# A change to a kernel

A Trainium2 kernel in raw Bass. Each change is traced through the code before it is run; then its result is given, and at the end why.

## The inputs

From the reference program:

~~~python
kernel_name = 'mk_decoder_postln_d4_seqx_r4_2c54ce'
~~~

The reference program's inputs, by name, type and shape:

~~~text
x: float32 [8, 256, 256]
ctx_1024: float32 [8, 120, 256]
fside_SxS2_0: float32 [256, 120]
mask_BxSxS2_ik1: int32 [8, 256, 120]
mask_BxS2_if0: int32 [8, 120]
L0_attn_Wq: float32 [256, 256]
L0_attn_bq: float32 [256]
L0_attn_Wk: float32 [256, 256]
L0_attn_bk: float32 [256]
L0_attn_Wv: float32 [256, 256]
L0_attn_bv: float32 [256]
L0_attn_Wo: float32 [256, 256]
L0_attn_bo: float32 [256]
L0_xattn_Wq: float32 [256, 256]
L0_xattn_bq: float32 [256]
L0_xattn_Wk: float32 [256, 256]
L0_xattn_bk: float32 [256]
L0_xattn_Wv: float32 [256, 256]
L0_xattn_bv: float32 [256]
L0_ffn_Wg: float32 [256, 8]
L0_ffn_W_in: float32 [8, 256, 1024]
L0_ffn_W_out: float32 [8, 512, 256]
L1_attn_w_lqkv: float32 [128, 384]
L1_attn_b_lqkv: float32 [384]
L1_attn_w_gqkv: float32 [128, 384]
L1_attn_b_gqkv: float32 [384]
L1_attn_w_comp: float32 [1024, 256]
L1_attn_b_comp: float32 [256]
L1_attn_w_lproj: float32 [128, 128]
L1_attn_b_lproj: float32 [128]
L1_attn_w_gproj: float32 [128, 128]
L1_attn_b_gproj: float32 [128]
L1_attn_w_gate: float32 [256, 2]
L1_attn_b_gate: float32 [2]
L1_xattn_WQ: float32 [16, 256, 16]
L1_xattn_WK: float32 [16, 256, 16]
L1_xattn_WV: float32 [16, 256, 16]
L1_xattn_WO: float32 [256, 256]
L1_ffn_weight: float32 [256, 256]
L1_ffn_bias: float32 [256]
L2_attn_proj_w: float32 [256, 768]
L2_attn_proj_b: float32 [768]
L2_attn_filter_time: float32 [2, 1, 512, 256]
L2_xattn_Wq: float32 [256, 256]
L2_xattn_bq: float32 [256]
L2_xattn_Wk: float32 [256, 256]
L2_xattn_bk: float32 [256]
L2_xattn_Wv: float32 [256, 256]
L2_xattn_bv: float32 [256]
L2_xattn_random_weights: float32 [256, 256]
L2_xattn_random_bias: float32 [256]
L2_ffn_router_W: float32 [256, 15]
L2_ffn_router_b: float32 [15]
L2_ffn_sW1: float32 [256, 256]
L2_ffn_sb1: float32 [256]
L2_ffn_sW2: float32 [256, 256]
L2_ffn_sb2: float32 [256]
L2_ffn_eW1: float32 [15, 256, 256]
L2_ffn_eb1: float32 [15, 256]
L2_ffn_eW2: float32 [15, 256, 256]
L2_ffn_eb2: float32 [15, 256]
L3_attn_Wq: float32 [256, 256]
L3_attn_bq: float32 [256]
L3_attn_Wk: float32 [256, 256]
L3_attn_bk: float32 [256]
L3_attn_Wv: float32 [256, 2048]
L3_attn_bv: float32 [2048]
L3_attn_gamma: float32 [256]
L3_attn_beta: float32 [256]
L3_xattn_Wq: float32 [256, 256]
L3_xattn_Wk: float32 [256, 256]
L3_xattn_Wv: float32 [256, 256]
L3_xattn_gq: float32 [16]
L3_xattn_bq: float32 [16]
L3_xattn_gk: float32 [16]
L3_xattn_bk: float32 [16]
L3_xattn_Wp: float32 [256, 256]
L3_xattn_bp: float32 [256]
L3_ffn_wqkv: float32 [2, 256, 1536]
L3_ffn_q_scale: float32 [2, 64]
L3_ffn_k_scale: float32 [2, 64]
L3_ffn_wo: float32 [2, 512, 256]
L3_ffn_ln_g: float32 [2, 256]
L3_ffn_ln_b: float32 [2, 256]
L3_ffn_w1: float32 [2, 256, 1364]
L3_ffn_b1: float32 [2, 1364]
L3_ffn_w2: float32 [2, 682, 256]
L3_ffn_b2: float32 [2, 256]
~~~

## The kernel

This version passes the check below. Parts that the changes do not touch are left out, as marked.

~~~python
from contextlib import ExitStack, contextmanager
import numpy as np
import concourse.bass as bass
from concourse import mybir
F32 = mybir.dt.float32
BF16 = mybir.dt.bfloat16
I32 = mybir.dt.int32
U32 = mybir.dt.uint32
ALU = mybir.AluOpType
ACT = mybir.ActivationFunctionType
AX = mybir.AxisListType
P = 128
B, L, D = 8, 256, 256
LC = 120
T = B * L
TILES = T // P
GROUP = 2 * L
GROUPS = T // GROUP
GT = GROUP // P
GC = 2 * LC
KT = D // P
LN_EPS = 1e-5
MASKED = -1e30
class Names:
    pass
def signals_of_even_turns(sem):
    S = Names()
    S.x_copied = S.q_stored = sem("x_copied_or_q_stored")
    S.max_done = S.k_normed = sem("max_done_or_k_normed")
    S.probs_done = S.scalar_step = sem("probs_done_or_scalar_step")
    S.out_done = S.x_in_used = sem("out_done_or_x_in_used")
    S.out_stored = S.q_squared = sem("out_stored_or_q_squared")
    S.y_done = S.gate_stored = sem("y_done_or_gate_stored")
    S.residual_done = S.blank_done = sem("residual_done_or_blank_done")
    S.var_done = sem("var_done")
    S.rstd_done = sem("rstd_done")
    S.xT_done = sem("xT_done")
    S.vector_step = S.mu_done = sem("vector_step_or_mu_done")
    S.pool_step = sem("pool_step")
    S.aux_done = S.v_done = sem("aux_done_or_v_done")
    S.aux_stored = S.probsT_done = sem("aux_stored_or_probsT_done")
    S.hid_done = S.slots_loaded_0 = sem("hid_done_or_slots_loaded_0")
    S.hid_stored = S.slots_loaded_1 = sem("hid_stored_or_slots_loaded_1")
    S.x_normed = sem("x_normed")
    S.xT_stored = sem("xT_stored")
# ... lines 46 to 52 stand in the diff
    S.shareT_done = S.oT_done = sem("shareT_done_or_oT_done")
    S.shareT_stored = S.oT_stored = sem("shareT_stored_or_oT_stored")
    S.row_turned = S.outT_stored = sem("row_turned_or_outT_stored")
    S.row_stored = S.out_turned = sem("row_stored_or_out_turned")
    S.inner_done = S.pair0_stored = sem("inner_done_or_pair0_stored")
    S.inner_stored = S.pair1_stored = sem("inner_stored_or_pair1_stored")
    S.back_summed = S.side_added = sem("back_summed_or_side_added")
    S.mid_stored = S.q_done = sem("mid_stored_or_q_done")
    S.mid_turned = S.k_done = sem("mid_turned_or_k_done")
    S.back_loaded_0 = S.sums_done = sem("back_loaded_0_or_sums_done")
    S.back_loaded_1 = S.k_squared = sem("back_loaded_1_or_k_squared")
    S.back_loaded_2 = S.q_summed = sem("back_loaded_2_or_q_summed")
    S.back_loaded_3 = S.k_summed = sem("back_loaded_3_or_k_summed")
    S.row_loaded_0 = S.rq_done = sem("row_loaded_0_or_rq_done")
    S.row_loaded_1 = S.rk_done = sem("row_loaded_1_or_rk_done")
    S.row_loaded_2 = S.q_rotated = sem("row_loaded_2_or_q_rotated")
    S.row_loaded_3 = S.gate_done = sem("row_loaded_3_or_gate_done")
    S.row_loaded_4 = S.xc_stored = sem("row_loaded_4_or_xc_stored")
    S.row_loaded_5 = S.sq_stored = sem("row_loaded_5_or_sq_stored")
    S.row_loaded_6 = S.spread_done = sem("row_loaded_6_or_spread_done")
    S.row_loaded_7 = S.root_done = sem("row_loaded_7_or_root_done")
    S.bias_loaded_0 = S.inverse_done = sem("bias_loaded_0_or_inverse_done")
    S.bias_loaded_1 = S.xc_scaled = sem("bias_loaded_1_or_xc_scaled")
    S.bias_loaded_2 = S.xn_stored = sem("bias_loaded_2_or_xn_stored")
    S.bias_loaded_3 = S.bias_added = sem("bias_loaded_3_or_bias_added")
    S.bias_loaded_4 = sem("bias_loaded_4")
    S.bias_loaded_5 = sem("bias_loaded_5")
    return S, [S.x_copied, S.bias_loaded_5], 52
def signals_of_odd_turns(sem):
    S = Names()
    S.qk_done = S.oT_stored = sem("odd_qk_done_or_oT_stored")
    S.q_stored = S.gk_done = sem("odd_q_stored_or_gk_done")
    S.k_stored = sem("odd_k_stored")
    S.v_done = sem("odd_v_done")
    S.v_stored = sem("odd_v_stored")
    S.scores_done = sem("odd_scores_done")
    S.max_done = S.gk_stored = sem("odd_max_done_or_gk_stored")
    S.probs_done = sem("odd_probs_done")
    S.probsT_done = sem("odd_probsT_done")
    S.probsT_stored = S.hid_done = sem("odd_probsT_stored_or_hid_done")
    S.out_done = sem("odd_out_done")
    S.y_done = sem("odd_y_done")
    S.residual_done = sem("odd_residual_done")
    S.var_done = S.k_normed = sem("odd_var_done_or_k_normed")
    S.rstd_done = S.q_squared = sem("odd_rstd_done_or_q_squared")
    S.xT_done = sem("odd_xT_done")
    S.vector_step = sem("odd_vector_step")
    S.scalar_step = S.back0_stored = sem("odd_scalar_step_or_back0_stored")
    S.pool_step = S.gv_done = sem("odd_pool_step_or_gv_done")
    S.aux_done = S.oT_done = sem("odd_aux_done_or_oT_done")
    S.aux_stored = S.gv_stored = sem("odd_aux_stored_or_gv_stored")
    S.hid_stored = S.back1_stored = sem("odd_hid_stored_or_back1_stored")
    S.x_normed = S.k_squared = sem("odd_x_normed_or_k_squared")
    S.side_added = sem("odd_side_added")
    S.xT_stored = sem("odd_xT_stored")
    S.q_done = S.cg_done = sem("odd_q_done_or_cg_done")
    S.k_done = S.cg_stored = sem("odd_k_done_or_cg_stored")
    S.q_rotated = S.pre_stats = sem("odd_q_rotated_or_pre_stats")
    S.q_turned = S.pre_mean = sem("odd_q_turned_or_pre_mean")
    S.stats_done = S.q_summed = sem("odd_stats_done_or_q_summed")
    S.mean_done = S.k_summed = sem("odd_mean_done_or_k_summed")
    S.y_added = S.rq_done = sem("odd_y_added_or_rq_done")
    S.sums_done = S.rk_done = sem("odd_sums_done_or_rk_done")
    S.spread_done = S.k_straight = sem("odd_spread_done_or_k_straight")
    S.root_done = S.k_turned = sem("odd_root_done_or_k_turned")
    S.inverse_done = sem("odd_inverse_done")
    S.xc_scaled = sem("odd_xc_scaled")
    S.xn_stored = sem("odd_xn_stored")
    S.gelu_done = sem("odd_gelu_done")
    S.bias_added = sem("odd_bias_added")
    S.k_rounded = sem("odd_k_rounded")
    S.gate_stored = sem("odd_gate_stored")
    S.zeros_done = sem("odd_zeros_done")
    S.mid_stored = sem("odd_mid_stored")
    S.mid_turned = sem("odd_mid_turned")
    S.masks_done = S.pre_var = sem("odd_masks_done_or_pre_var")
    S.tables_done = S.pre_rstd = sem("odd_tables_done_or_pre_rstd")
    S.first_stored = S.pre_normed = sem("odd_first_stored_or_pre_normed")
    S.back_loaded_0 = S.out_stored = sem("odd_back_loaded_0_or_out_stored")
    S.back_loaded_1 = S.outT_stored = sem("odd_back_loaded_1_or_outT_stored")
    S.back_loaded_2 = S.out_turned = sem("odd_back_loaded_2_or_out_turned")
    S.back_loaded_3 = S.pair0_stored = sem("odd_back_loaded_3_or_pair0_stored")
    S.slots_loaded_0 = S.pair1_stored = sem("odd_slots_loaded_0_or_pair1_stored")
    S.slots_loaded_1 = S.mu_done = sem("odd_slots_loaded_1_or_mu_done")
    S.slots_loaded_2 = S.xc_stored = sem("odd_slots_loaded_2_or_xc_stored")
    S.row_loaded_0 = S.sq_stored = sem("odd_row_loaded_0_or_sq_stored")
    S.row_loaded_1 = sem("odd_row_loaded_1")
    S.row_loaded_2 = sem("odd_row_loaded_2")
    S.row_loaded_3 = sem("odd_row_loaded_3")
    S.row_loaded_4 = sem("odd_row_loaded_4")
    S.row_loaded_5 = sem("odd_row_loaded_5")
    S.row_loaded_6 = sem("odd_row_loaded_6")
    S.row_loaded_7 = sem("odd_row_loaded_7")
    S.bias_loaded_0 = sem("odd_bias_loaded_0")
    S.bias_loaded_1 = sem("odd_bias_loaded_1")
    S.bias_loaded_2 = sem("odd_bias_loaded_2")
    S.bias_loaded_3 = sem("odd_bias_loaded_3")
    S.bias_loaded_4 = sem("odd_bias_loaded_4")
    S.bias_loaded_5 = sem("odd_bias_loaded_5")
    S.gate_done = sem("odd_gate_done")
    return S, [S.qk_done, S.gate_done], 70
SPEC = {
# ... lines 155 to 167 left out
    8: [("w1", 32, 256), ("w2", 32, 256), ("b1", 1, 32), ("b2", 1, 256), ("sb2", 1, 256), ("wr", 2, 16),
# ... lines 169 to 173 left out
    11: [("wqkv", 4, 1536), ("wo", 8, 256), ("w1", 4, 1536), ("b1", 2, 12), ("w2", 12, 256),
# ... lines 175 to 183 left out
    at, out = PLACE[stage], {}
# ... lines 185 to 191 left out
    def __init__(self, K, at=0):
        self.K, self.at = K, at
# ... lines 194 to 216 left out
    K.S = K.signals[K.turns % 2]
def start_weights(sp, K, stage):
    at = PLACE[stage]
# ... lines 220 to 226 left out
def load_weights(nc, K, stage, first=lambda sp: None):
# ... lines 228 to 253 left out
def signals_of_features(S):
# ... lines 255 to 262 left out
    N.max_done = S.slots_loaded_2
# ... lines 264 to 284 left out
    N.xT_stored = S.zeros_done
# ... lines 286 to 292 left out
        at, left = 0, list(parts)
# ... lines 294 to 317 left out
        K.S = programs[0][1]
# ... lines 319 to 327 left out
        K.S = K.S_next
        for _ in later:
            pass
        K.S = signals
# ... lines 332 to 376 left out
def mm(nc, out, pairs):
    for i, (lhsT, rhs) in enumerate(pairs):
        ins = nc.tensor.matmul(out, lhsT, rhs, start=(i == 0), stop=(i == len(pairs) - 1))
    return ins
# ... lines 381 to 391 left out
def tail_buffers(K, A, xn=None):
    t = Names()
    t.r = A(GT, D)
    t.xn = A(GT, D) if xn is None else xn
# ... lines 396 to 399 left out
def tail_vector(nc, v, K, t, g, y=None, residual=None, whole=None, before=0, round=0, bank=0):
    S = K.S
# ... lines 402 to 411 left out
def add_x(nc, v, K, t, g, y, p, round=0):
# ... lines 413 to 416 left out
    S = K.S
# ... lines 418 to 425 left out
def normalise_tiles(nc, v, K, t, g, round=0, bank=0):
    S = K.S
    for p in range(GT // 2):
        v.wait_ge(S.rstd_done, 2 * round + p + 1)
        for i in (2 * p, 2 * p + 1):
            nc.vector.tensor_scalar(t.xn[:, i, :], t.r[:, i, :], t.mv[:, i, 0:1], t.rstd[:, i:i + 1],
# ... lines 432 to 453 left out
def run_late(nc, K, t, body, bank, make_r=None, load=lambda sp, g: None):
# ... lines 455 to 476 left out
def tail_pool(nc, pool, K, t, round=0):
# ... lines 478 to 482 left out
def tail_tensor(nc, pe, K, t, before=0, bank=0):
    for p in range(GT // 2):
        pe.wait_ge(K.S.norm_done, before + 2 * GT + 2 * p + 2)
        turn_pair(nc, K, t.xn, p, bank)
def turn_pair(nc, K, x, p, bank=0):
# ... lines 488 to 492 left out
def store_pair(K, copy, g, p, bank=0):
    return copy(K.x_feat[:, :, bass.ds(g * GROUP + 2 * p * P, 2 * P)],
                K.bank[bank + p][:, :].rearrange("p (k t) -> p k t", k=KT))
def tail_scalar(nc, a, K, t, g, before=0, round=0, bank=0):
    for p in range(GT // 2):
        a.wait_ge(K.S.norm_done, before + 2 * GT + 2 * p + 2)
        nc.scalar.copy(K.x_tok[:, bass.ds(g * GT + 2 * p, 2), :], t.xn[:, 2 * p:2 * p + 2, :]
# ... lines 500 to 504 left out
def softmax_buffers(K, A, width=512, turned=512):
# ... lines 506 to 516 left out
    S = K.S
# ... lines 518 to 528 left out
        for c, keys, to in C.turned(u):
# ... lines 530 to 554 left out
    S = K.S
# ... lines 556 to 559 left out
        ins = nc.tensor.transpose(K.bank[C.aux_bank][:, i * P:(i + 1) * P], outT[:, n % 2, i * P:(i + 1) * P],
                                  K.ident[:])
    ins.then_inc(S.out_turned, 1)
def softmax_scalar(nc, a, K, C, b, outT):
    S = K.S
# ... lines 565 to 582 left out
    S = K.S
# ... lines 584 to 620 left out
    S = K.S
# ... lines 622 to 627 left out
    S = K.S
# ... lines 629 to 637 left out
    S, n = K.S, b % 2
    v.wait_ge(S.residual_done, b + 1)
    for i in range(2):
        ins = nc.vector.bn_stats(t.stats[:, n, i, :], K.x_tok[:, 2 * b + i, :])
# ... lines 642 to 644 left out
        ins = nc.vector.bn_aggr(t.mv[:, n, i, :], t.stats[:, n, i, :])
# ... lines 646 to 656 left out
        ins = nc.vector.tensor_scalar(x, x, t.mv[:, b % 2, i, 0:1], t.rstd[:, b % 2, i:i + 1], ALU.subtract, ALU.mult)
# ... lines 658 to 671 left out
def heads_out(nc, K, A, weight, X, Z, least=None):
    S = K.S
    c = Names()
    H, HD, QUADS = 16, 16, 4
# ... lines 676 to 746 left out
    c.out_rows, c.free, c.turn_out, c.turn_o, c.output, c.turn_x = out_rows, free, turn_out, turn_o, output, turn_x
# ... lines 748 to 750 left out
def linear_attention(nc, K):
    W, S, A = weights_of(K, 0), K.S, Arena(K)
    H, HD = 16, 16
# ... lines 754 to 766 left out
    def sync(sp):
# ... lines 768 to 774 left out
        sp.wait_ge(S.zeros_done, 1)
# ... lines 776 to 779 left out
    def gpsimd(p):
        nc.gpsimd.memset(zeros, 0.0).then_inc(S.zeros_done, 1)
# ... lines 782 to 947 left out
    program.end = A.at
# ... lines 949 to 953 left out
        ins = nc.tensor.transpose(K.bank[k][:, i * P:(i + 1) * P], flat[:, i, k * P:(k + 1) * P], K.ident[:])
    ins.then_inc(K.S.oT_done, 1)
def project_out(nc, pe, K, o, oT, wo, groups):
    S = K.S
# ... lines 958 to 970 left out
def add_output_bias(nc, v, K, g, bias, y, t, late, gates=0):
    S = K.S
# ... lines 973 to 984 left out
def one_head(nc, K, A, W, scores_from, ready=lambda pe, b: None):
    S = K.S
# ... lines 987 to 1082 left out
    W, S, A = weights_of(K, 1), K.S, Arena(K, first.end)
# ... lines 1084 to 1203 left out
    program.end = A.at
# ... lines 1205 to 1208 left out
    K.S_next = signals_after_linear(earlier)
    K.S = K.S_next
    second = cross_attention(nc, K, first, earlier)
    K.S = earlier
    run_stages(nc, K, first, second, 35)
def mixture_top2(nc, K):
    W, S, A = weights_of(K, 2), K.S, Arena(K)
    E, TOP, HT, ROW, SETS = 8, 2, 4, 258, 3
# ... lines 1217 to 1234 left out
    at = A.at
    sheets = A(TOP, TILES, ROW)
    A.at = at
    xt, xT, hT = A(SETS, EACH, ROW), A(2, KT, WIDE), A(2, HT, WIDE)
    gelu, y = A(2, WIDE), A(RING, D)
    got = [K.weights[:, r * 2 * TOP * D:(r + 1) * 2 * TOP * D] for r in range(4)]
# ... lines 1241 to 1249 left out
    slots_loaded = [S.slots_loaded_0, S.slots_loaded_1, S.slots_loaded_2]
# ... lines 1251 to 1505 left out
        ins = nc.gpsimd.affine_select(out=m, in_=m, compare_op=ALU.is_ge, fill=MASKED, base=0,
                                      pattern=[[-sign, P]], channel_multiplier=sign)
# ... lines 1508 to 1513 left out
def local_global_attention(nc, K):
    W, S, A = weights_of(K, 3), K.S, Arena(K)
    H, HD = 8, 16
# ... lines 1517 to 1946 left out
    at = HIGH + words(5)
# ... lines 1948 to 1950 left out
    q.peak, q.peaks, q.most, q.scale, q.back = small[:, 0:B], small[:, 8:10], small[:, 10:11], small[:, 12:14], small[:, 14:16]
    q.out_scale = small[:, 16:17]
    return q
def side_attention(nc, K):
    W, S, A = weights_of(K, 4), K.S, Arena(K)
    H, HD = 16, 16
# ... lines 1957 to 2158 left out
    W, S, A = weights_of(K, 5), K.S, Arena(K)
# ... lines 2160 to 2278 left out
    program.end = A.at
# ... lines 2280 to 2287 left out
    W, S, A = weights_of(K, 6), K.S, Arena(K, first.end)
# ... lines 2289 to 2482 left out
    program.end = A.at
# ... lines 2484 to 2487 left out
    W, S, A = weights_of(K, 7), K.S, Arena(K, first.end)
# ... lines 2489 to 2646 left out
    program.end = A.at
    return program
def quantised_to_features(nc, K):
    S = K.S
    S2, S3 = signals_of_convolution(S), signals_of_features(S)
    first = quantised_linear(nc, K, S2)
    K.S = S2
    second = long_convolution(nc, K, first, S)
    K.S = S3
# ... lines 2656 to 2659 left out
def mixture_top3(nc, K):
    W, S, A = weights_of(K, 8), K.S, Arena(K)
# ... lines 2662 to 2669 left out
    got = [K.weights[:, n * 2 * TOP * D:(n + 1) * 2 * TOP * D] for n in range(4)]
    bias1 = A(SETS, 2)
    xt, xT, hT, y = A(ROWS, ROW), A(2, KT, P), A(2, KT, P), A(RING, D)
    hid = A(2, GROUP)
    mid = hid[:, 0, :].rearrange("p (n d) -> p n d", n=2)
# ... lines 2675 to 2693 left out
    CHUNKS = 4
# ... lines 2695 to 2699 left out
    with turn(nc, K) as block:
        @block.sync
        def _(sp):
            weights_are_in(sp, K, 8)
            sp.dma_start(W["b2"][E:E + 1, 0, :], W["sb2"][E:E + 1, 0, :]).then_inc(K.bias_copied, 16)
            sp.wait_ge(S.table_done, 1)
# ... lines 2706 to 2783 left out
        def _(pe):
# ... lines 2785 to 2794 left out
            def shared_hidden(g):
                for m in range(2):
                    if g:
                        pe.wait_ge(S.hid_stored, 2 * (g - 1) + m + 1)
                    mm(nc, K.bank[2 + m][:, :],
                       [(W["w1"][:, 2 * E + k, m * P:(m + 1) * P], K.x_feat[:, k, g * GROUP:(g + 1) * GROUP])
# ... lines 2801 to 2817 left out
            for g in range(GROUPS):
# ... lines 2819 to 2822 left out
                for i in range(2):
# ... lines 2824 to 2828 left out
                    for n in range(2):
                        tile = slice((2 * i + n) * P, (2 * i + n + 1) * P)
                        ins = mm(nc, K.bank[4 + i][:, n * D:(n + 1) * D],
                                 [(hid[:, m, tile], W["w2"][:, 2 * E + m, :]) for m in range(2)] +
# ... lines 2833 to 2842 left out
            def inner(j, e):
# ... lines 2844 to 2846 left out
                mm(nc, K.bank[2 + j % 2][:, 0:D],
                   [(xT[:, j % 2, k, :], W["w1"][:, bass.ds(2 * e + k, 1), :].rearrange("p o c -> p (o c)"))
# ... lines 2849 to 2857 left out
            def outer(j, e):
# ... lines 2859 to 2861 left out
                mm(nc, K.bank[4 + j % 2][:, 0:D],
                   [(hT[:, j % 2, m, :], W["w2"][:, bass.ds(2 * e + m, 1), :].rearrange("p o c -> p (o c)"))
# ... lines 2864 to 2866 left out
            pe.wait_ge(S.table_done, 1)
# ... lines 2868 to 2901 left out
        def _(a):
# ... lines 2903 to 2908 left out
            for g in range(GROUPS):
                for m in range(2):
# ... lines 2911 to 2913 left out
                    nc.scalar.activation(hid[:, m, :], K.bank[2 + m][:, :], ACT.Relu,
# ... lines 2915 to 2937 left out
        def _(v):
# ... lines 2939 to 3003 left out
            nc.vector.tensor_copy(table, owner).then_inc(S.table_done, 1)
# ... lines 3005 to 3043 left out
def grouped_attention(nc, K):
    W, S, A = weights_of(K, 9), K.S, Arena(K)
    H, HD = 8, 32
# ... lines 3047 to 3052 left out
    vh, xn = A(2, 2, H, HD), A(2, 2, D)
# ... lines 3054 to 3062 left out
        for kind, at in (("tail", BACK + 2), ("x", 2), ("q", 3), ("k", 4), ("v", 5)):
# ... lines 3064 to 3068 left out
    with turn(nc, K) as block:
# ... lines 3070 to 3092 left out
        def _(pe):
# ... lines 3094 to 3096 left out
            def turn_x(b):
                pe.wait_ge(S.pre_normed, b + 1)
                take("x", b)
                for k in range(KT):
                    for i in range(2):
                        ins = nc.tensor.transpose(K.bank[Y][:, (2 * k + i) * P:(2 * k + i + 1) * P],
                                                  xn[:, b % 2, i, k * P:(k + 1) * P], K.ident[:])
# ... lines 3104 to 3255 left out
        def _(v):
# ... lines 3257 to 3267 left out
            def pre_normalise(b):
# ... lines 3269 to 3271 left out
                for i in range(2):
                    ins = nc.vector.tensor_scalar(xn[:, b % 2, i, :], K.x_tok[:, 2 * b + i, :], pre.mv[:, b % 2, i, 0:1],
# ... lines 3274 to 3355 left out
def sigmoid_attention(nc, K):
    W, S, A = weights_of(K, 10), K.S, Arena(K)
    H, HD, PAD = 16, 16, 32
# ... lines 3359 to 3373 left out
        for at, kind in enumerate(("q", "kv", "q turned", "k turned")):
# ... lines 3375 to 3634 left out
    at = np.arange(L, dtype=np.float64)[:, None]
# ... lines 3636 to 3650 left out
def local_attention(nc, K, W, layer):
    S, A = K.S, Arena(K)
    H, HD, PAIRS = 8, 64, 4
# ... lines 3654 to 3657 left out
    SM, TB, X, F, M = (0, 1), (2, 3), 4, (5, 6), 7
# ... lines 3659 to 3986 left out
                squared, summed, raised = ((S.q_squared, S.q_summed, S.rq_done), (S.k_squared, S.k_summed, S.rk_done))[c]
                v.wait_ge(squared, n + 1)
                if n:
                    v.wait_ge(raised, n)
                nc.vector.tensor_reduce(norm[:, c, :], sq[:, c, :].rearrange("p (h d) -> p h d", h=H), AX.X, ALU.add
                                        ).then_inc(S.hid_done, 1)
                v.wait_ge(S.hid_done, 2 * n + c + 1)
                if c == 0:
                    nc.vector.tensor_scalar(norm[:, 0, :], norm[:, 0, :], 1e-24, 1 / 64, ALU.max, ALU.mult
                                            ).then_inc(summed, 1)
                else:
                    nc.vector.tensor_scalar(norm[:, 1, :], norm[:, 1, :], 1e-24, None, ALU.max).then_inc(summed, 1)
            def rotate(n, c):
                cos, sin = [rot[:, n % 2, 2 * c + m:2 * c + m + 1, :].broadcast_to([P, H, HD]) for m in range(2)]
                bank = K.bank[F[c]][:, :].rearrange("p (h d) -> p h d", h=H)
                s3 = straight[:, c, :].rearrange("p (h d) -> p h d", h=H)
                t3 = turned[:, c, :].rearrange("p (h d) -> p h d", h=H)
                v.wait_ge((S.q_squared, S.k_squared)[c], n + 1)
                if n == 0:
                    v.wait_ge(S.tables_done, 1)
                if n:
                    v.wait_ge((S.q_rotated, S.k_normed)[c], n)
                nc.vector.tensor_tensor(t3[:, :, 0:32], bank[:, :, 32:64], sin[:, :, 0:32], ALU.mult)
                ins = nc.vector.tensor_tensor(t3[:, :, 32:64], bank[:, :, 0:32], sin[:, :, 32:64], ALU.mult)
                if n:
                    v.wait_ge((S.q_turned, S.k_turned)[c], n)
                if c == 1:
                    nc.vector.tensor_tensor(s3, bank, cos, ALU.mult).then_inc(S.k_straight, 1)
                    return
                ins.then_inc(S.aux_stored, 1)
                v.wait_ge(S.aux_stored, 2 * n + 1)
                nc.vector.tensor_tensor(bank, bank, cos, ALU.mult).then_inc(S.aux_stored, 1)
                v.wait_ge(S.aux_stored, 2 * n + 2)
                nc.vector.tensor_tensor(s3, bank, t3, ALU.add).then_inc(S.q_rotated, 1)
            def residual(b):
                v.wait_ge(S.y_done, b + 1)
                if b == 0:
                    v.wait_ge(K.x_saved_stored, 16)
                x2 = K.x_tok[:, 2 * b:2 * b + 2, :]
                nc.vector.tensor_tensor(x2, K.bank[M][:, :].rearrange("p (i d) -> p i d", i=2), x2, ALU.add
                                        ).then_inc(S.residual_done, 1)
            for t in range(STEPS):
                if (u := unit_of(t - LEAD - 4)) is not None:
                    normalise(u)
                if (u := unit_of(t - LEAD)) is not None:
                    tops(u)
                if (n := tile_of(t - 2)) is not None:
                    norms(n, 1)
                    rotate(n, 1)
                if (u := unit_of(t - LEAD - 5)) is not None:
                    store_back(u)
                if (u := unit_of(t - LEAD - 1)) is not None:
                    store_probs(u)
                if (n := tile_of(t - 1)) is not None:
                    norms(n, 0)
                    rotate(n, 0)
                if (b := batch_of(t - LEAD - 9)) is not None:
                    residual(b)
def plain_tensor(nc, pe, K, r, round=0):
    for p in range(GT // 2):
        pe.wait_ge(K.S.residual_done, GT * round + 2 * p + 2)
        turn_pair(nc, K, r, p)
def plain_scalar(nc, a, K, r, g, round=0):
    for p in range(GT // 2):
        a.wait_ge(K.S.residual_done, GT * round + 2 * p + 2)
        nc.scalar.copy(K.x_tok[:, bass.ds(g * GT + 2 * p, 2), :], r[:, 2 * p:2 * p + 2, :]).then_inc(K.S.x_tok_stored, 1)
        if p == 0:
            a.wait_ge(K.S.xT_done, 2 * round + 1)
            store_pair(K, nc.scalar.copy, g, 0).then_inc(K.S.pair0_stored, 1)
def plain_vector(nc, v, K, g, round=0):
    v.wait_ge(K.S.xT_done, 2 * round + 2)
    store_pair(K, nc.vector.tensor_copy, g, 1).then_inc(K.S.pair1_stored, 1)
def local_ffn(nc, K, W, layer, last):
    S, A = K.S, Arena(K)
    HT, LEAD, RING = 6, 6, 4
    CHUNKS, PART = B * HT, 64
    OUT = LEAD + HT + 2
    STEPS = HT * (B - 1) + OUT + 5
    MEAN, VAR, Y, TURN = 4, 5, 6, 7
    xc, sq, xn = A(2, KT, L), A(KT, L), A(2, KT, L)
    std = A(L)
    mean_of, eps, gate_bias = A(P), A(1), A(1)
    gelu, hid = A(2, L), A(2, HT, L)
    x_in = A(2, 2, D)
    tail = tail_buffers2(A)
    w1, w2 = W["w1"][:, 2 * layer:2 * layer + 2, :], W["w2"][:, HT * layer:HT * layer + HT, :]
    def x2(b):
        return K.x_tok[:, 2 * b:2 * b + 2, :]
    def columns(b, k):
        return K.x_feat[:, k, b * L:(b + 1) * L - k], slice(k, L)
    with turn(nc, K) as block:
        if last:
            @block.sync
            def _(sp):
                saved = K.x_saved.rearrange("(b i p) d -> b p i d", i=2, p=P)
                result = K.out.rearrange("(b i p) d -> b p i d", i=2, p=P)
                for b in range(B + 2):
                    if b < B:
                        if b >= 2:
                            sp.wait_ge(S.x_in_used, b - 1)
                        sp.dma_start(x_in[:, b % 2, :, :], saved[b]).then_inc(K.x_in_loaded[b % 2], 16)
                for b in range(B):
                    sp.wait_ge(S.x_normed, b + 1)
                    sp.dma_start(result[b], x2(b)).then_inc(K.result_stored, 16)
                sp.wait_ge(K.result_stored, 16 * B)
        @block.gpsimd
# ... lines 4093 to 4098 stand in the diff
                if (b := at_step(t, HT, B)) is not None:
                    nc.gpsimd.tensor_tensor(x2(b), x2(b), W["b2"][:, layer:layer + 1, :].broadcast_to([P, 2, D]), ALU.add
                                            ).then_inc(S.bias_added, 1)
                    if last:
                        p.wait_ge(S.bias_added, b + 1)
                        p.wait_ge(K.x_in_loaded[b % 2], 16 * (b // 2 + 1))
                        nc.gpsimd.tensor_tensor(x2(b), x2(b), x_in[:, b % 2, :, :], ALU.add).then_inc(S.x_in_used, 1)
        @block.tensor
        def _(pe):
            def mean(b):
                if b == 0:
                    pe.wait_ge(S.pool_step, 1)
                if b:
                    pe.wait_ge(S.xc_stored, b)
                for k in range(KT):
                    x, cols = columns(b, k)
                    ins = nc.tensor.matmul(K.bank[MEAN][:, cols], mean_of, x, start=k == 0, stop=k == KT - 1)
                ins.then_inc(S.mu_done, 1)
            def variance(b):
                pe.wait_ge(S.sq_stored, b + 1)
                if b:
                    pe.wait_ge(S.root_done, b)
                mm(nc, K.bank[VAR][:, 0:L], [(mean_of, sq[:, k, :]) for k in range(KT)]).then_inc(S.spread_done, 1)
            def hidden(n):
                b, f = divmod(n, HT)
                if f == 0:
                    pe.wait_ge(S.xn_stored, b + 1)
                if n >= RING:
                    pe.wait_ge(S.hid_stored, n - RING + 1)
                bank = K.bank[n % RING]
                if f < HT - 1:
                    for c in range(2):
                        at = (c * HT + f) * P
# ... lines 4132 to 4150 stand in the diff
                if b:
                    pe.wait_ge(S.xT_stored, b)
                for k in range(KT):
                    for i in range(2):
                        ins = nc.tensor.transpose(K.bank[TURN][:, (2 * k + i) * P:(2 * k + i + 1) * P],
                                                  K.x_tok[:, 2 * b + i, k * P:(k + 1) * P], K.ident[:])
                ins.then_inc(S.xT_done, 1)
            for t in range(STEPS):
                if (b := at_step(t, HT, B)) is not None:
                    mean(b)
                if (n := at_step(t - LEAD, 1, CHUNKS)) is not None:
                    hidden(n)
                if (b := at_step(t - 2, HT, B)) is not None:
                    variance(b)
                if (b := at_step(t - OUT, HT, B)) is not None:
                    output(b)
                if not last and (b := at_step(t - OUT - 2, HT, B)) is not None:
                    turn_result(b)
        @block.scalar
        def _(a):
            def squares(b):
                a.wait_ge(S.xc_stored, b + 1)
                if b:
                    a.wait_ge(S.spread_done, b)
                nc.scalar.activation(sq.rearrange("p k t -> p (k t)"), xc[:, b % 2, :, :].rearrange("p k t -> p (k t)"),
                                     ACT.Square).then_inc(S.sq_stored, 1)
            def root(b):
                a.wait_ge(S.spread_done, b + 1)
                if b:
                    a.wait_ge(S.xn_stored, b)
                nc.scalar.activation(std, K.bank[VAR][:, 0:L], ACT.Sqrt, bias=eps).then_inc(S.root_done, 1)
            def gelus(n):
                f = n % HT
                a.wait_ge(S.hid_done, n + 1)
                if n >= 2:
                    a.wait_ge(S.hid_stored, n - 1)
                if f < HT - 1:
                    nc.scalar.activation(gelu[:, n % 2, :], K.bank[n % RING][:, L:2 * L], ACT.Gelu,
                                         bias=W["b1"][:, layer, HT + f:HT + f + 1]).then_inc(S.gelu_done, 1)
                else:
                    nc.scalar.activation(gelu[0:PART, n % 2, :], K.bank[n % RING][PART:2 * PART, 0:L], ACT.Gelu,
                                         bias=gate_bias[PART:2 * PART, :]).then_inc(S.gelu_done, 1)
            def store_result(b):
                a.wait_ge(S.xT_done, b + 1)
                nc.scalar.copy(K.x_feat[:, :, b * L:(b + 1) * L], K.bank[TURN][:, :].rearrange("p (k t) -> p k t", k=KT)
                               ).then_inc(S.xT_stored, 1)
            a.wait_ge(S.pool_step, 1)
            nc.scalar.copy(gate_bias[PART:2 * PART, :], W["b1"][0:PART, layer, 2 * HT - 1:2 * HT]).then_inc(S.scalar_step, 1)
            a.wait_ge(S.scalar_step, 1)
            for t in range(STEPS):
                if (b := at_step(t, HT, B)) is not None:
                    squares(b)
                if not last and (b := at_step(t - OUT - 2, HT, B)) is not None:
                    store_result(b)
                if (n := at_step(t - LEAD, 1, CHUNKS)) is not None:
                    gelus(n)
                if (b := at_step(t - 2, HT, B)) is not None:
                    root(b)
        @block.vector
        def _(v):
            def centre(b):
                v.wait_ge(S.mu_done, b + 1)
                if b >= 2:
                    v.wait_ge(S.xn_stored, b - 1)
                nc.vector.tensor_scalar(xc[:, b % 2, 1, 0:1], K.bank[MEAN][:, 0:1], -1.0, None, ALU.mult)
                for k in range(KT):
                    x, cols = columns(b, k)
                    ins = nc.vector.tensor_tensor(xc[:, b % 2, k, cols], x, K.bank[MEAN][:, cols], ALU.subtract)
                ins.then_inc(S.xc_stored, 1)
            def inverse(b):
                v.wait_ge(S.root_done, b + 1)
                nc.vector.reciprocal(std, std).then_inc(S.inverse_done, 1)
            def normalise(b):
                v.wait_ge(S.sq_stored, b + 1)
                v.wait_ge(S.inverse_done, b + 1)
                if b >= 2:
                    v.wait_ge(S.hid_done, HT * (b - 1))
                for k in range(KT):
                    ins = nc.vector.scalar_tensor_tensor(out=xc[:, b % 2, k, :], in0=xc[:, b % 2, k, :],
                                                         scalar=W["lg"][:, layer, k:k + 1], in1=std, op0=ALU.mult,
                                                         op1=ALU.mult)
                ins.then_inc(S.xc_scaled, 1)
                v.wait_ge(S.xc_scaled, b + 1)
                for k in range(KT):
                    ins = nc.vector.tensor_scalar(xn[:, b % 2, k, :], xc[:, b % 2, k, :], W["lb"][:, layer, k:k + 1], None,
                                                  ALU.add)
                ins.then_inc(S.xn_stored, 1)
            def products(n):
                b, f = divmod(n, HT)
                v.wait_ge(S.gelu_done, n + 1)
                if f == 0 and b >= 2:
                    v.wait_ge(S.y_done, b - 1)
                rows = slice(0, P if f < HT - 1 else PART)
                nc.vector.scalar_tensor_tensor(out=hid[rows, b % 2, f, :], in0=K.bank[n % RING][rows, 0:L],
                                               scalar=W["b1"][rows, layer, f:f + 1], in1=gelu[rows, n % 2, :],
                                               op0=ALU.add, op1=ALU.mult).then_inc(S.hid_stored, 1)
            def residual(b):
                v.wait_ge(S.y_done, b + 1)
                if last:
                    v.wait_ge(S.x_in_used, b + 1)
                else:
                    v.wait_ge(S.bias_added, b + 1)
                nc.vector.tensor_tensor(x2(b), x2(b), K.bank[Y][:, :].rearrange("p (i d) -> p i d", i=2), ALU.add
                                        ).then_inc(S.residual_done, 1)
            for t in range(STEPS):
                if (b := at_step(t, HT, B)) is not None:
                    centre(b)
                if (b := at_step(t - 4, HT, B)) is not None:
                    normalise(b)
                if (b := at_step(t - 3, HT, B)) is not None:
                    inverse(b)
                if last and (b := at_step(t - OUT - 2, HT, B)) is not None:
                    batch_normalise(nc, v, K, tail, b)
                if (b := at_step(t - OUT - 1, HT, B)) is not None:
                    residual(b)
                    if last:
                        batch_statistics(nc, v, K, tail, b)
                if (n := at_step(t - LEAD, 1, CHUNKS)) is not None:
                    products(n)
def local_transformer(nc, K):
    W = weights_of(K, 11)
    for layer in range(2):
        local_attention(nc, K, W, layer)
        local_ffn(nc, K, W, layer, last=(layer == 1))
SUBLAYERS = [linear_and_cross, taken_along, mixture_top2, local_global_attention, side_attention, quantised_to_features, taken_along, taken_along, mixture_top3, grouped_attention, sigmoid_attention, local_transformer]
def decoder(nc, K, x_tok, x_feat, ctx_feat, mask, out):
    with ExitStack() as ctx:
        def sbuf(name, shape, dt=F32):
            return ctx.enter_context(nc.sbuf_tensor(name, shape, dt))
        K.x_tok = sbuf("x_tok", [P, TILES, D])
        K.x_feat = sbuf("x_feat", [P, KT, T])
        K.ctx_feat = sbuf("ctx_feat", [P, KT, B * LC])
        K.weights = sbuf("weights", [P, WEIGHT_WORDS])
        K.work = sbuf("work", [P, WORK_WORDS])
        K.ident = sbuf("ident", [P, P])
        K.ident16 = sbuf("ident16", [P, P], BF16)
        K.minus_half = sbuf("minus_half", [P, 64])
        K.head_mask = sbuf("head_mask", [P, 8])
        K.bank = [ctx.enter_context(nc.psum_tensor(f"bank{i}", [P, 512], F32)) for i in range(8)]
        K.signals, K.ranges, K.turns = [], [], 0
        for allocate in (signals_of_even_turns, signals_of_odd_turns):
            names, (first, last), count = allocate(lambda name: ctx.enter_context(nc.semaphore(name)))
            assert last.num + 1 - first.num == count
            K.signals.append(names)
            K.ranges.append(range(first.num, last.num + 1))
        K.S = K.signals[0]
        K.pool_ended = ctx.enter_context(nc.semaphore("pool_ended"))
        K.mark = sbuf("mark", [P, 1])
        K.weights_loaded = ctx.enter_context(nc.semaphore("weights_loaded"))
        x_feat_loaded = ctx.enter_context(nc.semaphore("x_feat_loaded"))
        K.inputs_loaded = ctx.enter_context(nc.semaphore("inputs_loaded"))
        K.mask_loaded = ctx.enter_context(nc.semaphore("mask_loaded"))
        K.x_saved_stored = ctx.enter_context(nc.semaphore("x_saved_stored"))
        K.result_stored = ctx.enter_context(nc.semaphore("result_stored"))
        K.out = out
        K.mask = mask
        K.rows = nc.dram_tensor("head_rows", (B, 8, L, 32), F32, kind="Internal").ap()
        K.x_saved = nc.dram_tensor("x_saved", (T, D), F32, kind="Internal").ap()
        K.slots_in = nc.dram_tensor("slots_in", (6400, D), F32, kind="Internal").ap()
        K.slots_out = nc.dram_tensor("slots_out", (5120, D), F32, kind="Internal").ap()
        K.sent_top2 = [ctx.enter_context(nc.semaphore(f"sent_top2_{r}")) for r in range(4)]
        K.scattered_top2 = ctx.enter_context(nc.semaphore("scattered_top2"))
        K.back_cleared = ctx.enter_context(nc.semaphore("back_cleared"))
        K.x_in_loaded = [ctx.enter_context(nc.semaphore(f"x_in_loaded_{r}")) for r in range(2)]
        K.y_in = [ctx.enter_context(nc.semaphore(f"y_in_{r}")) for r in range(2)]
        K.heads_out = [ctx.enter_context(nc.semaphore(f"heads_out_{r}")) for r in range(2)]
        K.rows_in = nc.dram_tensor("rows_in", (62 * P, 258), F32, kind="Internal").ap()
        K.rows_back = nc.dram_tensor("rows_back", (3 * T, D), F32, kind="Internal").ap()
        K.weights_part = ctx.enter_context(nc.semaphore("weights_part"))
        K.rows_cleared = ctx.enter_context(nc.semaphore("rows_cleared"))
        K.bias_copied = ctx.enter_context(nc.semaphore("bias_copied"))
        K.scattered_in = ctx.enter_context(nc.semaphore("scattered_in"))
        K.sent = [ctx.enter_context(nc.semaphore(f"sent_{r}")) for r in range(4)]
        S = K.S
        K.blank = sbuf("blank", [P, 2])
        with turn(nc, K) as block:
            @block.sync
            def _(sp):
                sp.dma_start(K.x_feat[:], x_feat.rearrange("(k p) t -> p k t", p=P)).then_inc(x_feat_loaded, 16)
                start_weights(sp, K, K.stages[0])
                sp.dma_start(K.x_tok[:], x_tok.rearrange("(i p) d -> p i d", p=P)).then_inc(K.inputs_loaded, 16)
                sp.dma_start(K.ctx_feat[:], ctx_feat.rearrange("(k p) t -> p k t", p=P)).then_inc(K.inputs_loaded, 16)
                sp.wait_ge(x_feat_loaded, 16)
            @block.gpsimd
            def _(p):
                nc.gpsimd.memset(K.minus_half[:], -0.5)
                nc.gpsimd.memset(K.blank[:, 0:1], 0.0)
# ... lines 4338 to 4409 left out
def pack_8(I):
# ... lines 4411 to 4413 left out
    return {"w1": experts(i["eW1"], i["sW1"]).reshape(-1, D), "w2": experts(i["eW2"], i["sW2"]).reshape(-1, D),
# ... lines 4415 to 4430 left out
def pack_11(I):
    i = named(I, "L3_ffn_")
    hidden = i["w2"].shape[1]
# ... lines 4434 to 4438 left out
    return {"wqkv": i["wqkv"].reshape(-1, 1536), "wo": i["wo"].reshape(-1, D), "w1": halves(i["w1"]).reshape(-1, 1536),
            "b1": cols(halves(i["b1"])), "w2": pad_rows(i["w2"], 768, 1).reshape(-1, D), "b2": on_all(i["b2"]),
# ... lines 4441 to 4449 left out
    K = Names()
    K.stages = [0, 1, 2, 3, 4, 5, 6, 7, 8, 9, 10, 11]
# ... lines 4452 to 4469 left out
    K.packed = {s: ap[f"weights_{s}"] for s in K.stages}
# ... lines 4471 to 4474 left out
~~~

## The check

Each version is built for the chip and then run in the instruction-level simulator with its race detector on. The run must end, and the outputs must be finite and agree with the reference within bounds. A version can fail by a data race, a semaphore race, a deadlock, NaN or inf, wrong values, a read of memory that it has not written, or a refusal by the build. The simulator fills memory that was never written with NaN and refuses most reads of bytes that still belong to an earlier tile. The race detector takes semaphore waits and drains, with what follows from them, as order. Queue order serves between TensorE's matmuls and transposes, except in the row-tile case below; on another engine it does not order a compute instruction's write after an earlier compute instruction's read, whatever the distance. It also counts as data races, when nothing orders them, two engines on one PSUM bank and 32-partition quadrant, reads included; two matmuls from different row tiles of one tiling mode into one bank and quadrant; and two Pool instructions in which different Q7 cores both read or both write the same 16 partitions, the cores being counted from each operand's start partition. A wait on an engine's compute instruction covers its earlier compute instructions. Most reads of SBUF or PSUM bytes last written under another tensor's name are refused, padding included.

## Change 1, to the kernel above

~~~diff
--- before.py
+++ after.py
@@ -46,7 +46,7 @@
     S.stats_done = sem("stats_done")
     S.mean_done = sem("mean_done")
     S.y_added = S.gelu_done = sem("y_added_or_gelu_done")
-    S.table_done = S.slots_loaded_2 = sem("table_done_or_slots_loaded_2")
+    S.table_done = S.slots_loaded_2 = S.zeros_done = sem("table_done_or_slots_loaded_2_or_zeros_done")
     S.slot_done = S.k_stored = sem("slot_done_or_k_stored")
     S.hot_done = S.v_stored = sem("hot_done_or_v_stored")
     S.share_done = S.scores_done = sem("share_done_or_scores_done")
@@ -4093,6 +4093,7 @@
         def _(p):
             nc.gpsimd.memset(mean_of, 1.0 / D)
             nc.gpsimd.memset(eps, LN_EPS).then_inc(S.pool_step, 1)
+            nc.gpsimd.memset(hid[PART:P, :, HT - 1, :], 0.0).then_inc(S.zeros_done, 1)
             for t in range(STEPS):
                 if last and (b := at_step(t - OUT - 1, HT, B)) is not None:
                     batch_power(nc, p, K, tail, b)
@@ -4132,19 +4133,19 @@
                         ins = mm(nc, bank[:, c * L:(c + 1) * L],
                                  [(w1[:, k, at:at + P], xn[:, b % 2, k, :]) for k in range(KT)])
                 else:
-                    for c in range(2):
-                        at = (c * HT + f) * P
-                        ins = mm(nc, bank[c * PART:(c + 1) * PART, 0:L],
-                                 [(w1[:, k, at:at + PART], xn[:, b % 2, k, :]) for k in range(KT)])
+                    ins = mm(nc, bank[:, 0:L],
+                             [(w1[:, k, :].rearrange("p (c f j) -> p c f j", c=2, f=HT)[:, :, f, 0:PART],
+                               xn[:, b % 2, k, :]) for k in range(KT)])
                 ins.then_inc(S.hid_done, 1)
             def output(b):
                 pe.wait_ge(S.hid_stored, HT * (b + 1))
+                if b == 0:
+                    pe.wait_ge(S.zeros_done, 1)
                 if b:
                     pe.wait_ge(S.residual_done, b)
                 for i in range(2):
                     ins = mm(nc, K.bank[Y][:, i * D:(i + 1) * D],
-                             [(hid[:, b % 2, f, i * P:(i + 1) * P], w2[:, f, :]) for f in range(HT - 1)] +
-                             [(hid[0:PART, b % 2, HT - 1, i * P:(i + 1) * P], w2[0:PART, HT - 1, :])])
+                             [(hid[:, b % 2, f, i * P:(i + 1) * P], w2[:, f, :]) for f in range(HT)])
                 ins.then_inc(S.y_done, 1)
             def turn_result(b):
                 pe.wait_ge(S.residual_done, b + 1)
~~~

### Trace

1. Hunks in order.
 - Even signals: `S.zeros_done` becomes a third name of the semaphore of `table_done` and `slots_loaded_2`.
 - `local_ffn`, Pool: a third memset writes `hid[PART:P, :, HT - 1, :]`, partitions 64 to 127, both buffers, chunk 5, and increments `zeros_done`.
 - `hidden`, last chunk: two 64-column matmul groups into partitions 0 to 63 and 64 to 127 of a bank become one group into all 128, with a stationary operand of shape [128, 2, 64].
 - `output`: a wait on `zeros_done` at b = 0; chunk 5 now contracts over 128 rows of `hid` and `w2`.

2. Does the alias disturb the semaphore count? It allocates nothing, so the asserted 52 still holds. Does anything printed in `local_ffn` use `table_done` or `slots_loaded_2`? Its names include `pool_step`, `scalar_step`, `mu_done`, `xc_stored`, `sq_stored`, `hid_done` (slots_loaded_0), `hid_stored` (slots_loaded_1), `gelu_done` (y_added), and `y_done`. None is the shared semaphore. One increment meets one wait for 1. The odd set already has its own `zeros_done`. The suspicion of a semaphore race closes on the printed lines.

3. Is the new stationary operand the same data? The old columns were `(c * HT + f) * P` to that plus 64. With f = 5, c = 0 this is 640:704; c = 1 gives 1408:1472. The view `(c f j)` over 1536 has j = 128, so `[:, :, 5, 0:64]` names 640:704 and 1408:1472. Its flattened order puts value rows on output partitions 0 to 63 and gate rows on 64 to 127, as before. Partition is dim 0, and later dims step inside the row: 128 columns in all. The output is 256 fp32 in one bank. The operand is a strided SBUF read, legal for TensorE.

4. Accumulation in that bank: the group of k = 0, 1 starts with `start=True` and covers four quadrants at columns 0:256. One group replaces two groups in separate quadrants. For n = 5 the bank is 5 % 4 = 1, and `pe.wait_ge(S.hid_stored, 2)` means chunk 1, its former user, was consumed. For n = 11 the bank is 3 and the wait is 8, which covers chunk 7. For n = 47 it is bank 3 with wait 44. These close.

5. Who writes rows 64 to 127 of chunk 5 before `output` reads them? `products` writes `rows = slice(0, PART)` there, that is rows 0 to 63. The Pool memset covers the other half for both buffers. `output(0)` has `pe.wait_ge(S.zeros_done, 1)`, and later outputs follow on the same queue. Nothing printed rewrites those rows. b = 1 and b = 7 use buffer 1, also zeroed. Never-written memory is therefore not read.

6. Are `w2` rows 64 to 127 of chunk 5 finite? `pack_11` has `pad_rows(i["w2"], 768, 1)`, and the shape is 12 full chunks, so all 128 rows are loaded with packed data. The `hid` side is zero, so the product adds zero as long as the pad is finite. `pad_rows` itself is left out; nothing printed points to a nonfinite pad.

7. Now the memset's neighbours on Pool:
 `nc.gpsimd.memset(mean_of, 1.0 / D)`
 `nc.gpsimd.memset(eps, LN_EPS).then_inc(S.pool_step, 1)`
 `nc.gpsimd.memset(hid[PART:P, :, HT - 1, :], 0.0).then_inc(S.zeros_done, 1)`
 No Pool wait stands between the second and third. Their bytes differ, so an ordinary overlap is absent. Does the rule on Q7 cores close too? The check counts cores from each operand's start partition. `eps` starts at 0: core 0 writes 0 to 15, core 4 writes 64 to 79, core 7 writes 112 to 127. `hid[PART:P, ...]` starts at 64: core 0 writes 64 to 79, core 1 writes 80 to 95, core 2 writes 96 to 111, core 3 writes 112 to 127. So partitions 64 to 79 are written by core 4 in one instruction and core 0 in the next.

8. Could Pool order save this? The Trainium skill's GPSIMD Engine Reference says consecutive Pool instructions are not a barrier between Q7 cores: a core starts its next share as soon as its own share is finished. Core 0 may thus begin the `hid` memset while core 4 is still on `eps`. `pool_step` is awaited by TensorE and ScalarE, never by Pool here, so it orders nothing between these two. The stated check counts exactly this pair as a race, on write against write of the same 16 partitions.

9. The other neighbour: at t = 0, `at_step(0, HT, B)` gives b = 0, and Pool issues `nc.gpsimd.tensor_tensor(x2(b), x2(b), ...)` over partitions 0 to 127 without a Pool wait. The `batch_power` branch lies at t - OUT - 1, thus negative at t = 0 with OUT = 14. Core 4 writes 64 to 79 of `x_tok` just after core 0 wrote 64 to 79 of `hid`. It is a second pair of the same kind. In the old code all of these operands began at partition 0, so each group of 16 kept one core.

10. `products(5)` on VectorE writes rows 0 to 63 while the memset touches 64 to 127, so those two are disjoint. Removing the row restriction on the last matmul of `output` leaves full-height row tiles, so no row-tile conflict arises.

11. Weighing: arithmetic, banks, initialisation and the alias all hold. The unordered Pool writes by differing cores occur at the very start of the turn, on every schedule, in both layers. The forecast is a data race report, with the `eps` and `hid` memsets, or the `hid` memset and the first bias addition, as the pair. The remaining doubt is whether the detector demands more than shared partitions.

Verdict before the run: it fails with a data race (chance of passing: 17 in 100).

### Result

The version was refused by the build.

~~~text
AssertionError: matmul: the stationary operand (lhsT) lowers to [[28208, 128], [768, 2], [1, 64]], which must be a [K, M] pattern with exactly one free dimension (got 3 dims including the partition dim); slice or rearrange lhsT so its free dims merge (the compiler back end: "RHS AP can only have one free dimension")
  line 4107, in local_ffn: @block.tensor
  line 4163, in _: hidden(n)
  line 4136, in hidden: ins = mm(nc, bank[:, 0:L],
  line 379, in mm: ins = nc.tensor.matmul(out, lhsT, rhs, start=(i == 0), stop=(i == len(pairs) - 1))
~~~

## Trying a fix

The refusal is about the shape of the stationary operand in `hidden`, which step 3 called legal. The message's [768, 2] is the step between value and gate halves (HT * P = 6 * 128), [1, 64] is PART columns, and [28208, 128] is the partition dim. Offsets 640:704 and 1408:1472 cannot merge into one step, so the view `[:, :, f, 0:PART]` that the change brought in has two free dims where one is allowed. The old code took each half alone. A repair that keeps one group must supply the 128 columns at one step, for instance side by side, so Pool copies both halves into a small buffer before `pool_step`, which TensorE awaits in `mean(0)`. Steps 7 to 9 also found Pool writes whose start partitions 64 and 0 give different cores. The `hid` memset therefore starts at partition 0, and it moves before `pool_step` so that the stores of `products` into rows 0 to 63 come after it.

~~~diff
--- before.py
+++ after.py
@@ -4071,4 +4071,5 @@
     tail = tail_buffers2(A)
     w1, w2 = W["w1"][:, 2 * layer:2 * layer + 2, :], W["w2"][:, HT * layer:HT * layer + HT, :]
+    joined = A(KT, P)
     def x2(b):
         return K.x_tok[:, 2 * b:2 * b + 2, :]
@@ -4093,6 +4094,9 @@
         def _(p):
             nc.gpsimd.memset(mean_of, 1.0 / D)
+            nc.gpsimd.memset(hid[:, :, HT - 1, :], 0.0).then_inc(S.zeros_done, 1)
+            for c in range(2):
+                at = (c * HT + HT - 1) * P
+                nc.gpsimd.tensor_copy(joined[:, :, c * PART:(c + 1) * PART], w1[:, :, at:at + PART])
             nc.gpsimd.memset(eps, LN_EPS).then_inc(S.pool_step, 1)
-            nc.gpsimd.memset(hid[PART:P, :, HT - 1, :], 0.0).then_inc(S.zeros_done, 1)
             for t in range(STEPS):
                 if last and (b := at_step(t - OUT - 1, HT, B)) is not None:
@@ -4135,6 +4139,5 @@
                 else:
                     ins = mm(nc, bank[:, 0:L],
-                             [(w1[:, k, :].rearrange("p (c f j) -> p c f j", c=2, f=HT)[:, :, f, 0:PART],
-                               xn[:, b % 2, k, :]) for k in range(KT)])
+                             [(joined[:, k, :], xn[:, b % 2, k, :]) for k in range(KT)])
                 ins.then_inc(S.hid_done, 1)
             def output(b):
~~~

Each `joined[:, k, :]` is 128 adjacent columns, hence one free dim. TensorE and ScalarE await `pool_step`, and VectorE follows through `gelu_done`, so the copies and zeros precede their users. All Pool operands in the new lines start at partition 0. The buffer needs 256 words more per partition; the visible allocations come near 7800, below the 8256 of `sheets` in `mixture_top2`. The left-out turn boundary and the finite padding of `w2` remain small risks. Chance of passing: 86 in 100.

The patched version passed the check.

The run confirms that `joined[:, k, :]` passes the build and that the patched version passes the check; it was not run on a chip. The patch cures the fault and keeps the whole change. It gives up overlap: `mean(0)` and ScalarE's start now wait for the zeros and copies too, so the `zeros_done` wait is redundant. The Pool reordering was not tested alone. The space estimate leaves out `tail_buffers2`, whose body is not printed.

## Why change 1 failed

The deciding rule is the builder's, which credits it to the compiler back end: a stationary operand is a [K, M] pattern with one free dimension. Two free dims with counts above 1, as the 2 and 64 here, merge only where the outer step equals the inner count times the inner step. Before the change, `w1[:, k, at:at + PART]` took one run of adjacent columns per matmul, so nothing had to merge. The builder asserts the rule at the first `hidden(n)` on the `else` branch, n = 5.

On a chip. The build refuses this version, so no program exists and nothing reaches a chip.

The trace in hindsight. Step 3 went wrong. It found the two column ranges correctly, then closed with "The operand is a strided SBUF read, legal for TensorE." It took a total of 128 columns as enough, without writing the pattern out as [step, count] pairs to see whether it merges.

Step 11's "arithmetic, banks, initialisation and the alias all hold" left the operand's form unweighed, so it ranked a race above a build refusal that comes first.

The race of steps 7 to 9 was never reached in the failing version, because no program was built. By the check's rule on Q7 cores it is a second fault. The patched version does not have it, since its `hid` memset starts at partition 0, but no run showed the race by itself.

To carry over. When a change builds a matmul's stationary operand from a rearranged or doubly sliced view, write its free dims as [step, count] pairs and check that they merge into one; a correct element order and a total of 128 columns do not show it.
